# A change to a kernel

A Trainium2 kernel in Tile for eight cores. Each change is traced through the code before it is run; then its result is given, and at the end why.

## The inputs

From the reference program:

~~~python
kernel_name = 'mk_decoder_postln_d1_seqx_r8_d3d1ed'
~~~

The reference program's inputs, by name, type and shape, before any split over the cores:

~~~text
x: bfloat16 [64, 64, 256]
ctx_2048: bfloat16 [64, 64, 256]
L0_attn_qkv_w: bfloat16 [768, 256]
L0_attn_qkv_b: bfloat16 [768]
L0_attn_out_w: bfloat16 [256, 256]
L0_attn_out_b: bfloat16 [256]
L0_attn_alibi_slopes: bfloat16 [16]
L0_xattn_Wh: bfloat16 [2, 128, 128]
L0_xattn_wg_w: bfloat16 [256, 256]
L0_xattn_wo_w: bfloat16 [256, 256]
L0_xattn_gn_gamma: bfloat16 [256]
L0_xattn_gn_beta: bfloat16 [256]
L0_ffn_gate_w: bfloat16 [64, 256]
L0_ffn_experts_w1: bfloat16 [64, 176, 256]
L0_ffn_experts_w2: bfloat16 [64, 256, 176]
L0_ffn_shared_gate_up: bfloat16 [704, 256]
L0_ffn_shared_down: bfloat16 [256, 352]
~~~

## The kernel

This version passes the check below. Parts that the changes do not touch are left out, as marked.

~~~python
import contextlib
import functools
import math
import ml_dtypes
import numpy as np
import concourse.bass as bass
import concourse.tile as tile
from concourse import mybir
from concourse.libnrt import ArmIdentity, get_dma_mask_from_physical
AXES = ("core_a", "core_b", "hbm")
BF = mybir.dt.bfloat16
F32 = mybir.dt.float32
ALU = mybir.AluOpType
ACT = mybir.ActivationFunctionType
AX = mybir.AxisListType
NEG = -1.0e9
def input_shard_spec():
    return {
        "x": (AXES, None, None),
        "ctx_2048": (AXES, None, None),
        "L0_ffn_experts_w1": (AXES, None, None),
        "L0_ffn_experts_w2": (AXES, None, None),
    }
def _tables():
# ... lines 25 to 45 left out
    t2["later"] = np.tile(np.where((p[:, None] >= 64) & (idx_[None, :] < p[:, None] - 64), 1.0, 0.0), (1, 2))
    t2["wq"] = np.where((p[:, None] - 32) // 8 == 0, 1.0, np.tile(-idx_[None, :], (128, 2)))
# ... lines 48 to 56 left out
    D = np.where(expo[None] <= 0, gam[:, None, None] ** expo[None], 0.0)
    D = D / np.sqrt(D.sum(-1))[:, None, :] / math.sqrt(128.0)
# ... lines 59 to 70 left out
def kernel(tc, ins, outs):
    nc = tc.nc
    out = outs[0]
    GROUPS = [list(range(8))]
    tabs = _tables()
    dram = [nc.inline_tensor(tb, name="tbl%d" % i) for i, (tb, _) in enumerate(tabs)]
    with contextlib.ExitStack() as outer:
        cp = outer.enter_context(tc.sbuf_pool(name="const", bufs=1))
        wp = outer.enter_context(tc.sbuf_pool(name="work", bufs=2))
        early = contextlib.ExitStack()
        ep = early.enter_context(tc.sbuf_pool(name="early", bufs=1))
# ... lines 82 to 84 left out
        def ps(dt=F32):
            return pp.tile([128, 512 if dt == F32 else 1024], dt, name="ps", tag="ps")
        def pw(dt=F32):
            return pwp.tile([128, 2, 512 if dt == F32 else 1024], dt, name="pw", tag="pw")
        nc.scalar.preload_act_table_set("natural_log_exp_and_others")
        wall = cp.tile([128, 8, 5888], BF, name="wall")
        sall = cp.tile([128, 8, 64], F32, name="sall")
        x_sb = ep.tile([128, 4, 256], BF, name="x_sb", tag="g7")
        nc.sync.dma_start(out=x_sb[:], in_=ins["x"][:, :, :].rearrange("b (s t) d -> (b s) t d", t=4))
        Ts = [(cp if i in (0, 2, 3) else ep).tile([128, tb.shape[1]], BF if i < 3 else F32, name="T%d" % i) for i, (tb, _) in enumerate(tabs)]
        TO = {n: (i, a, b) for i, (_, o) in enumerate(tabs) for n, (a, b) in o.items()}
        def tb_(n):
            i, a, b = TO[n]
            return Ts[i][:, a:b]
        nc.scalar.dma_start(out=Ts[0][:], in_=dram[0][:, :])
        wqkv = ep.tile([128, 6, 256], BF, name="wqkv", tag="g12")
        nc.sync.dma_start(out=wqkv[:], in_=ins["L0_attn_qkv_w"][:, :].rearrange("(c p) h -> p c h", p=128))
        slop = ep.tile([128, 16], BF, name="slop")
        nc.scalar.dma_start(out=slop[:], in_=ins["L0_attn_alibi_slopes"][:].rearrange("(o n) -> o n", o=1).broadcast_to([128, 16]))
        rows = ep.tile([6, 128], BF, name="rows")
        nc.scalar.dma_start(out=rows[:], in_=ins["L0_attn_qkv_b"][:].rearrange("(m p) -> m p", p=128))
        nc.sync.dma_start(out=Ts[3][:], in_=dram[3][:, :])
        sl24 = ep.tile([56, 2], BF, name="sl24")
        nc.scalar.dma_start(out=sl24[32:56, :], in_=ins["L0_attn_alibi_slopes"][:].rearrange("(g n r) -> g n r", g=1, r=2).broadcast_to([3, 8, 2]))
        nc.sync.dma_start(out=Ts[1][:], in_=dram[1][:, :])
        RmX = ep.tile([128, 2, 128], BF, name="RmX")
# ... lines 111 to 113 left out
        orow = ep.tile([1, 256], BF, name="orow")
        nc.sync.dma_start(out=orow[:], in_=ins["L0_attn_out_b"][:].rearrange("(o n) -> o n", o=1))
        outw = ep.tile([128, 2, 256], BF, name="outw")
        nc.sync.dma_start(out=outw[:], in_=ins["L0_attn_out_w"][:, :].rearrange("(c p) h -> p c h", p=128))
        gate = ep.tile([64, 256], BF, name="gate")
        nc.sync.dma_start(out=gate[:], in_=ins["L0_ffn_gate_w"][:, :])
        ctx_sb = ep.tile([128, 4, 256], BF, name="ctx_sb")
        nc.sync.dma_start(out=ctx_sb[:], in_=ins["ctx_2048"][:, :, :].rearrange("(t b) s d -> (b s) t d", b=2))
        wh = ep.tile([128, 2, 128], BF, name="wh")
        nc.sync.dma_start(out=wh[:], in_=ins["L0_xattn_Wh"][:, :, :].rearrange("h d e -> d h e"))
        w1a = ep.tile([128, 8, 256], BF, name="w1a", tag="g4")
        w1b = ep.tile([96, 4, 256], BF, name="w1b")
# ... lines 126 to 129 left out
        w2n = ep.tile([128, 2, 8, 176], BF, name="w2n", tag="g6")
        for c in range(2):
            nc.sync.dma_start(out=w2n[:, c, :, :], in_=ins["L0_ffn_experts_w2"][:, c * 128:(c + 1) * 128, :].rearrange("a p i -> p a i"))
        wg = ep.tile([128, 2, 256], BF, name="wg")
        nc.sync.dma_start(out=wg[:], in_=ins["L0_xattn_wg_w"][:, :].rearrange("(c p) h -> p c h", p=128))
        wo = ep.tile([128, 2, 256], BF, name="wo")
        nc.sync.dma_start(out=wo[:], in_=ins["L0_xattn_wo_w"][:, :].rearrange("(c p) h -> p c h", p=128))
        gnb = ep.tile([128, 2, 256], BF, name="gnb")
        nc.sync.dma_start(out=gnb[:, 0, :], in_=ins["L0_xattn_gn_gamma"][:].rearrange("(o n) -> o n", o=1).broadcast_to([128, 256]))
        nc.sync.dma_start(out=gnb[:, 1, :], in_=ins["L0_xattn_gn_beta"][:].rearrange("(o n) -> o n", o=1).broadcast_to([128, 256]))
        sgu = ep.tile([128, 2, 3, 256], BF, name="sgu")
        sguv = ins["L0_ffn_shared_gate_up"]
        for g in range(2):
            nc.sync.dma_start(out=sgu[:, g, 0:2, :], in_=sguv[g * 352:g * 352 + 256, :].rearrange("(c p) h -> p c h", p=128))
            nc.sync.dma_start(out=sgu[0:96, g, 2, :], in_=sguv[g * 352 + 256:g * 352 + 352, :])
        sdn = ep.tile([128, 2, 352], BF, name="sdn")
        nc.sync.dma_start(out=sdn[:], in_=ins["L0_ffn_shared_down"][:, :].rearrange("(c p) i -> p c i", p=128))
        nc.sync.dma_start(out=Ts[2][:], in_=dram[2][:, :])
        ident = tb_("ident")
        ones = cp.tile([1, 128], BF, name="ones")
        nc.vector.memset(ones[:], 1.0)
        onec = cp.tile([128, 1], BF, name="onec")
        nc.vector.memset(onec[:], 1.0)
        vP = ep.tile([128, 4, 8, 64], BF, name="vP", tag="g5")
        nc.gpsimd.memset(vP[:], 0.0)
        eps = cp.tile([128, 2], F32, name="eps")
        nc.gpsimd.memset(eps[:, 0:1], 1e-5)
        nc.gpsimd.memset(eps[:, 1:2], 1e-3)
        mhalf = cp.tile([128, 1], F32, name="mhalf")
        nc.gpsimd.memset(mhalf[:], -0.5)
        ev = [0]
        def evac(out_ap, in_ap, eng=None):
            ev[0] += 1
            e = eng or ("v" if ev[0] % 2 else "s")
            if e == "v":
                nc.vector.tensor_copy(out_ap, in_ap)
            else:
                nc.scalar.copy(out_ap, in_ap)
        def trans(dst, s):
            np_ = s.shape[0]
            nc.tensor.transpose(dst, s, ident[0:np_, 0:np_])
        order = contextlib.ExitStack()
        order.enter_context(tc.manual_schedule(engines={mybir.EngineType.PE}))
        warm = ep.tile([128, 512], BF, name="warm", tag="g2")
        nc.vector.memset(warm[:], 0.0)
        wt = pw()
        for _ in range(6):
            nc.tensor.matmul(wt[:, 0], lhsT=warm[:, 0:128], rhs=warm[:], start=True, stop=True)
        xT = ep.tile([128, 2, 512], BF, name="xT", tag="g8")
        for c in range(2):
            t = ps(BF)
            for tt in range(4):
                trans(t[:, tt * 128:(tt + 1) * 128], x_sb[:, tt, c * 128:(c + 1) * 128])
            evac(xT[:, c].rearrange("p (n t) -> p t n", t=4), t[:, 0:512].rearrange("p (t n) -> p t n", t=4), "vs"[c])
        wqT = ep.tile([128, 2, 6, 128], BF, name="wqT", tag="g14")
        for mp in range(3):
            t = ps(BF)
            tv = t[:, 0:512].rearrange("p (c m n) -> p c m n", c=2, m=2)
            for m2 in range(2):
                for c in range(2):
                    trans(tv[:, c, m2], wqkv[:, mp * 2 + m2, c * 128:(c + 1) * 128])
            evac(wqT[:, :, mp * 2:mp * 2 + 2, :], tv, "vsv"[mp])
        t = ps(BF)
        trans(t[:, 0:6], rows[0:6, :])
        bcol = ep.tile([128, 6], F32, name="bcol")
        nc.vector.tensor_copy(bcol[:], t[:, 0:6])
        bvc = ep.tile([128, 2], BF, name="bvc")
        nc.vector.tensor_copy(bvc[:], t[:, 4:6])
        qbs = ep.tile([128, 2, 2], F32, name="qbs")
        nc.vector.tensor_tensor(qbs[:], bcol[:, 0:2].unsqueeze(2).to_broadcast([128, 2, 2]),
                                tb_("par").unsqueeze(1).to_broadcast([128, 2, 2]), ALU.mult)
        qE = ep.tile([128, 2, 8, 2, 64], BF, name="qE", tag="g3")
        kT = ep.tile([128, 2, 512], BF, name="kT", tag="g11")
# ... lines 203 to 221 left out
        wmine = cp.tile([128, 4, 1472], BF, name="wmine", tag="g0")
        nc.gpsimd.memset(wmine[:, :, 1216:1472], 0.0)
        def weights1(g, e_, one):
            m2 = slice(2 * g, 2 * g + 2)
            for hc in range(2):
                t = one(BF)
                for a in range(4):
                    trans(t[:, a * 128:(a + 1) * 128], w1a[:, 4 * g + a, hc * 128:(hc + 1) * 128])
                for m in range(2):
                    trans(t[:, 512 + m * 96:608 + m * 96], w1b[:, 2 * g + m, hc * 128:(hc + 1) * 128])
                evac(wmine[:, m2, hc * 352:hc * 352 + 256], t[:, 0:512].rearrange("p (m n) -> p m n", m=2), e_[hc])
                evac(wmine[:, m2, hc * 352 + 256:hc * 352 + 352], t[:, 512:704].rearrange("p (m n) -> p m n", m=2), e_[hc])
        def weights2(g, e_, one):
            m2 = slice(2 * g, 2 * g + 2)
            t0, t1 = one(BF), one(BF)
            for a in range(4):
                for c in range(2):
                    trans(t0[:, (a * 2 + c) * 128:(a * 2 + c + 1) * 128], w2n[:, c, 4 * g + a, 0:128])
            for m in range(2):
                for c in range(2):
                    for e2 in range(2):
                        nc.tensor.transpose(t1[64 * e2:64 * e2 + 48, m * 256 + c * 128:m * 256 + (c + 1) * 128], w2n[:, c, 4 * g + 2 * m + e2, 128:176],
                                            ident, tile_position=(0, 64 * e2))
            for m in range(2):
                evac(wmine[:, 2 * g + m, 704:1216], t0[:, m * 512:(m + 1) * 512], e_[0])
            for e2 in range(2):
                P = slice(64 * e2, 64 * e2 + 48)
                evac(wmine[P, m2, 1216:1472], t1[P, 0:512].rearrange("p (m n) -> p m n", m=2), e_[1])
        biasS = ep.tile([128, 4, 2, 64], BF, name="biasS")
        tmpS = ep.tile([128, 4, 2, 64], F32, name="tmpS", tag="g13")
        slv = slop[:].rearrange("p (c j r) -> p j c r", c=2, j=4)
        with tc.high_priority():
            for pr, eng in ((0, nc.vector), (1, nc.gpsimd)):
                P = slice(64 * pr, 64 * pr + 64)
# ... lines 256 to 258 left out
        P = slice(32, 56)
        v32 = ep.tile([56, 2, 64], F32, name="v32")
        lo32 = ep.tile([56, 2, 64], F32, name="lo32")
        hi = ep.tile([56, 2, 64], BF, name="hi")
# ... lines 263 to 269 left out
        mneg = ep.tile([128, 2, 4, 2, 4], BF, name="mneg")
# ... lines 271 to 285 left out
        PT = ep.tile([128, 4, 2, 2, 2, 2, 64], BF, name="PT", tag="g2")
        selm = tb_("selm").rearrange("p (j c b n) -> p j c b n", j=4, c=2, b=2)
        def scores_t(hf):
            tt_ = [ps() for jj in range(4)]
            for c in range(2):
                for b2 in range(2):
                    for bp in range(2):
                        b = hf * 4 + b2 * 2 + bp
                        for jj in range(4):
                            rp = slice(32 * jj, 32 * jj + 32)
                            o = tt_[jj][64 * bp:64 * bp + 64, (c * 2 + b2) * 128:(c * 2 + b2 + 1) * 128]
                            nc.tensor.matmul(o, lhsT=kT[rp, c, b * 64:(b + 1) * 64], rhs=qE[rp, c, b].rearrange("p r q -> p (r q)"),
                                             start=c == 0 and b2 == 0, stop=False, skip_group_check=True, tile_position=(32 * jj, 64 * bp))
            return tt_
        def row_max(hf):
            mt = ps(BF)
            nc.tensor.transpose(mt[0:32, 0:128], mneg[:, hf].rearrange("p j c b -> p (j c b)"), ident)
            with tc.high_priority():
                nc.vector.tensor_copy(RmX[0:32, hf, :], mt[0:32, 0:128])
        def soft(hf, tt_):
            for jj in range(4):
                for c in range(2):
                    for b2 in range(2):
                        nc.tensor.matmul(tt_[jj][:, (c * 2 + b2) * 128:(c * 2 + b2 + 1) * 128], lhsT=selm[:, jj, c, b2, :], rhs=RmX[:, hf, :], start=False, stop=True, skip_group_check=True)
                nc.scalar.activation(PT[:, jj, hf].rearrange("p c b r q -> p (c b r q)"), tt_[jj][:], ACT.Exp)
        y = cp.tile([128, 4, 256], BF, name="y")
# ... lines 312 to 322 left out
        vv = vP[:].rearrange("p (a b) j (r e d) -> p a b j r e d", a=2, r=2, e=2)
# ... lines 324 to 333 left out
        owT = ep.tile([128, 2, 256], BF, name="owT")
        gT = cp.tile([128, 2, 64], BF, name="gT")
# ... lines 336 to 348 left out
        brow = ep.tile([1, 256], BF, name="brow")
# ... lines 350 to 353 left out
        oT = ep.tile([128, 2, 8, 64], BF, name="oT", tag="g10")
        onesP = tb_("onesP").rearrange("p (r n) -> p r n", r=2)
        def pv_half(hf):
            db = [ps(), ps()]
            ob = [ps(), ps()]
            for par_ in range(2):
                for jj in range(4):
                    for bp in range(2):
                        P = slice(64 * bp, 64 * bp + 64)
# ... lines 363 to 366 left out
            for c in range(2):
                for b2 in range(2):
                    for par_ in range(2):
                        for jj in range(4):
                            for bp in range(2):
                                P = slice(64 * bp, 64 * bp + 64)
# ... lines 373 to 376 left out
            for bp in range(2):
                rc = wp.tile([128, 256], F32, name="rc")
                nc.scalar.activation(rc[:], db[bp][:, 0:256], ACT.Ln)
                nc.scalar.activation(rc[:], rc[:], ACT.Exp, scale=-1.0)
                nc.vector.tensor_tensor(oT[:, :, bass.ds(hf * 4 + bp, 2, 2), :], ob[bp][:, 0:256].rearrange("p (c b q) -> p c b q", c=2, b=2),
                                        rc[:].rearrange("p (c b q) -> p c b q", c=2, b=2), ALU.mult)
        pv_half(0)
        cT = ep.tile([128, 2, 512], BF, name="cT", tag="g12")
        t = pw(BF)
        for c in range(2):
            for tt in range(4):
                trans(t[:, c, tt * 128:(tt + 1) * 128], ctx_sb[:, tt, c * 128:(c + 1) * 128])
        for h in range(2):
            trans(t[:, h, 512:640], wh[:, h, :])
        evac(cT[:], t[:, :, 0:512], "v")
        whT = ep.tile([128, 2, 128], BF, name="whT")
        evac(whT[:], t[:, :, 512:640], "v")
        row_max(1)
        st1 = scores_t(1)
        soft(1, st1)
        zb = [ps(), ps()]
        zs = [zb[t // 2][:, (t % 2) * 256:(t % 2 + 1) * 256] for t in range(4)]
        for g in range(2):
            nc.tensor.matmul(zb[g][:], lhsT=ident, rhs=x_sb[:, 2 * g:2 * g + 2, :].rearrange("p t d -> p (t d)"), start=True, stop=False, skip_group_check=True)
            nc.tensor.matmul(zb[g][:], lhsT=ones[:], rhs=brow[:].unsqueeze(1).to_broadcast([1, 2, 256]), start=False, stop=False, skip_group_check=True)
        pv_half(1)
        K1 = ep.tile([128, 2, 512], BF, name="K1", tag="g14")
        t = pw()
        for h in range(2):
            nc.tensor.matmul(t[:, h], lhsT=wh[:, h, :], rhs=cT[:, h], start=True, stop=True)
        evac(K1[:], t[:], "s")
        oTf = oT[:].rearrange("p c b q -> p c (b q)")
        def stats(pieces, e, nm):
            res = []
            for g in range(0, 4, 2):
                mv = wp.tile([128, 2, 2], F32, name="mv" + nm)
                for i in range(2):
                    n = len(pieces[g + i])
                    st = wp.tile([128, n, 6], F32, name="st%d" % n)
                    for k_, p_ in enumerate(pieces[g + i]):
                        nc.vector.bn_stats(st[:, k_, :], p_)
                    nc.vector.bn_aggr(mv[:, i, :], st[:].rearrange("p n s -> p (n s)"))
                r = wp.tile([128, 2], F32, name="rstd" + nm)
                nc.scalar.activation(r[:], mv[:, :, 1], ACT.Ln, bias=eps[:, e:e + 1])
                nc.scalar.activation(r[:], r[:], ACT.Exp, scale=-0.5)
                res.append((mv, r))
            return res
        def negmr(mv, r, nm):
            m = wp.tile([128, 2], F32, name="nmr" + nm)
            nc.vector.scalar_tensor_tensor(m[:], mv[:, :, 0], -1.0, r[:], ALU.mult, ALU.mult)
            return m
        def layernorm(zs, o16, nm):
            for g, (mv, r) in enumerate(stats([[z] for z in zs], 0, nm)):
                m = negmr(mv, r, nm)
                nc.vector.tensor_scalar(o16[:, 2 * g, :], zs[2 * g], mv[:, 0, 0:1], r[:, 0:1], ALU.subtract, ALU.mult)
                nc.scalar.activation(o16[:, 2 * g + 1, :], zs[2 * g + 1], ACT.Identity, bias=m[:, 1:2], scale=r[:, 1:2])
        for t in range(4):
            for c in range(2):
                nc.tensor.matmul(zs[t], lhsT=oTf[:, c, t::4], rhs=owT[:, c], start=False, stop=c == 1, skip_group_check=True)
        K2 = ep.tile([128, 2, 512], BF, name="K2", tag="g3")
        t = pw()
        for h in range(2):
            nc.tensor.matmul(t[:, h], lhsT=whT[:, h, :], rhs=K1[:, h], start=True, stop=True)
        evac(K2[:], t[:], "s")
        x1b = ep.tile([128, 4, 256], BF, name="x1b")
        layernorm(zs, x1b, "1")
        x1T = ep.tile([128, 2, 4, 2, 64], BF, name="x1T", tag="g9")
        for c in range(2):
            t = ps(BF)
            for tt in range(4):
                trans(t[:, tt * 128:(tt + 1) * 128], x1b[:, tt, c * 128:(c + 1) * 128])
            tv = t[:, 0:512].rearrange("p (t h b s) -> p t h b s", t=4, h=2, b=4)
            for bh in range(2):
                evac(x1T[:, c, :, bh, :].rearrange("p b (s t) -> p t b s", t=4), tv[:, :, bh], "vs"[bh])
        smine = ep.tile([128, 64], F32, name="smine")
        sp = ps()
        for b in range(8):
            for h in range(2):
                nc.tensor.matmul(sp[64 * h:64 * h + 64, 0:64], lhsT=K2[:, h, b * 64:(b + 1) * 64], rhs=x1T[:, h, b % 4, b // 4, :],
                                 start=b == 0, stop=b == 7, skip_group_check=True, tile_position=(0, 64 * h))
        nc.vector.tensor_tensor(smine[:], sp[:, 0:64], tb_("dnT"), ALU.mult)
        cc.remote_dma_broadcast_einops(sall[:], smine[:], remote_sem=cc.sems[2], repeat="R p f -> S p R f")
        cc.wait_inc(cc.sems[2], 16, acquire=[sall[:]], block_collective=True)
        V = ep.tile([128, 2, 512], BF, name="V", tag="g13")
        t = pw()
        for b in range(8):
            for h in range(2):
                nc.tensor.matmul(t[64 * h:64 * h + 64, b // 4, (b % 4) * 128:(b % 4 + 1) * 128], lhsT=cT[:, h, b * 64:(b + 1) * 64], rhs=wh[:, h, :],
                                 start=b % 4 == 0, stop=True, skip_group_check=True, tile_position=(0, 64 * h))
        evac(V[:], t[:], "s")
        Wga = ep.tile([128, 4, 256], BF, name="Wga", tag="g12")
        Wgm = ep.tile([128, 4, 256], BF, name="Wgm", tag="g3")
        Wbt = ep.tile([128, 4, 256], BF, name="Wbt", tag="g14")
        for half in range(2):
            t = ps()
            for t2 in range(2):
                tt = half * 2 + t2
                for c in range(2):
                    nc.tensor.matmul(t[:, t2 * 256:(t2 + 1) * 256], lhsT=x1T[:, c, tt].rearrange("p h s -> p (h s)"), rhs=wg[:, c, :], start=t2 == 0 and c == 0, stop=c == 1, skip_group_check=True)
            nc.scalar.activation(Wga[:, half * 2:half * 2 + 2].rearrange("p t n -> p (t n)"), t[:], ACT.Relu)
        nc.vector.tensor_tensor(Wgm[:], Wga[:], gnb[:, 0, :].unsqueeze(1).to_broadcast([128, 4, 256]), ALU.mult)
        nc.vector.tensor_tensor(Wbt[:], Wga[:], gnb[:, 1, :].unsqueeze(1).to_broadcast([128, 4, 256]), ALU.mult)
        weights1(0, "vv", ps)
        weights2(0, "ss", ps)
        cc.remote_dma_broadcast_einops(wall[:, :, 0:2944], wmine[:, 0:2, :].rearrange("p m n -> p (m n)"), remote_sem=cc.sems[0], repeat="R p f -> S p R f")
        cc.wait_inc(cc.sems[0], 16, acquire=[wall[:, :, 0:2944]])
        def send1():
            cc.remote_dma_broadcast_einops(wall[:, :, 2944:5888], wmine[:, 2:4, :].rearrange("p m n -> p (m n)"), remote_sem=cc.sems[1], repeat="R p f -> S p R f")
            cc.wait_inc(cc.sems[1], 16, acquire=[wall[:, :, 2944:5888]])
            cctx.__exit__(None, None, None)
        early_ps.close()
        pa = outer.enter_context(tc.psum_pool(name="pa", bufs=1, reuse_waits="tile"))
        pr = outer.enter_context(tc.psum_pool(name="pr", bufs=4, reuse_waits="tile"))
        mid = contextlib.ExitStack()
        pc = mid.enter_context(tc.psum_pool(name="pc", bufs=1, reuse_waits="tile"))
        banks, turn = [pr] * 4, [0]
        def rot(dt=F32):
            turn[0] += 1
            pool = banks[turn[0] % len(banks)]
            return pool.tile([128, 512 if dt == F32 else 1024], dt, name="rot", tag="rot")
        ssum = ep.tile([128, 64], F32, name="ssum")
        nc.vector.tensor_reduce(ssum[:], sall[:].rearrange("p r f -> p f r"), axis=AX.X, op=ALU.add)
        AT = ep.tile([128, 64], BF, name="AT")
        sneg = ep.tile([128, 64], F32, name="sneg")
        nc.vector.tensor_scalar(sneg[:], ssum[:], -1.0, 1.0, ALU.mult, ALU.max)
        nc.vector.tensor_tensor(AT[:], ssum[:], sneg[:], ALU.max)
        ob = pc.tile([128, 2, 2, 2, 128], F32, name="ob")
        for g in range(2):
            for bh in range(2):
                for h in range(2):
                    P = slice(64 * h, 64 * h + 64)
                    nc.tensor.matmul(ob[64 * bh:64 * bh + 64, h, g], lhsT=AT[P, :], rhs=V[P, bh, g * 256:(g + 1) * 256], start=g == 0, stop=True, skip_group_check=True, tile_position=(64 * h, 64 * bh))
        sguT = cp.tile([128, 2, 2, 352], BF, name="sguT")
        sdT = cp.tile([128, 3, 256], BF, name="sdT")
        def shared_weights():
            for hc in range(2):
                t = rot(BF)
                for g in range(2):
                    for k in range(3):
                        n = 128 if k < 2 else 96
                        trans(t[:, g * 352 + k * 128:g * 352 + k * 128 + n], sgu[0:n, g, k, hc * 128:(hc + 1) * 128])
                    nc.scalar.copy(sguT[:, hc, g], t[:, g * 352:g * 352 + 352])
            t = rot(BF)
            tv = t[:, 0:768].rearrange("p (k h) -> p k h", k=3)
            for k in range(3):
                n = 128 if k < 2 else 96
                for c in range(2):
                    trans(tv[0:n, k, c * 128:(c + 1) * 128], sdn[:, c, k * 128:k * 128 + n])
                nc.scalar.copy(sdT[0:n, k], tv[0:n, k])
        G = ep.tile([128, 4, 256], BF, name="G", tag="g11")
        dg = ep.tile([128, 4, 128], BF, name="dg", tag="Rm")
        def half_stats(pieces, e, nm):
            mv = wp.tile([128, 2, 2], F32, name="mv" + nm)
            for i in range(2):
                st = wp.tile([128, 6], F32, name="st")
                nc.vector.bn_stats(st[:], pieces[i])
                nc.vector.bn_aggr(mv[:, i, :], st[:])
            r = wp.tile([128, 2], F32, name="rstd" + nm)
            nc.scalar.activation(r[:], mv[:, :, 1], ACT.Ln, bias=eps[:, e:e + 1])
            nc.scalar.activation(r[:], r[:], ACT.Exp, scale=-0.5)
            return mv, r
        for g in range(2):
            mv, r = half_stats([ob[:, :, g, i] for i in range(2)], 1, "g")
            for i in range(2):
                t = 2 * g + i
                nc.vector.scalar_tensor_tensor(G[:, t].rearrange("p (h e) -> p h e", h=2), ob[:, :, g, i], mv[:, i, 0:1], Wgm[:, t].rearrange("p (h e) -> p h e", h=2), ALU.subtract, ALU.mult)
            for i in range(2):
                nc.vector.tensor_scalar(dg[:, 2 * g + i, :], ident, r[:, i:i + 1], None, ALU.mult)
        GT = ep.tile([128, 2, 2, 4, 64], BF, name="GT", tag="g8")
        GTf = GT[:].rearrange("p c h b s -> p c (h b s)")
        x2b = cp.tile([128, 4, 256], BF, name="x2b")
        x2T = cp.tile([128, 2, 2, 2, 128], BF, name="x2T")
        zs = [pa.tile([128, 2, 256], F32, name="z", tag="acc%d" % g) for g in range(2)]
        for g in range(2):
            nc.tensor.matmul(zs[g][:].rearrange("p i d -> p (i d)"), lhsT=ident, rhs=x1b[:, 2 * g:2 * g + 2, :].rearrange("p t d -> p (t d)"), start=True, stop=False, skip_group_check=True)
        gts = []
        for g in range(2):
            t = rot()
            for i in range(2):
                for c in range(2):
                    nc.tensor.matmul(t[:, (c * 2 + i) * 128:(c * 2 + i + 1) * 128], lhsT=Wbt[:, 2 * g + i, c * 128:c * 128 + 128], rhs=ident, start=i == 0 and c == 0, stop=False, skip_group_check=True)
            gts.append(t)
        weights1(1, "ss", rot)
        for g in range(2):
            t = gts[g]
# ... lines 562 to 564 left out
            for c in range(2):
                evac(GT[:, c, :, 2 * g:2 * g + 2, :].rearrange("p h b s -> p b h s"), t[:, c * 256:(c + 1) * 256].rearrange("p (b h s) -> p b h s", b=2, h=2), ("ss", "vs")[g][c])
        for g in range(2):
            z = zs[g]
            for i in range(2):
                for c in range(2):
                    nc.tensor.matmul(z[:, i], lhsT=GTf[:, c, 2 * g + i::4], rhs=wo[:, c, :], start=False, stop=c == 1, skip_group_check=True)
        weights2(1, "ss", rot)
        send1()
        shared_weights()
        for g in range(2):
            z = zs[g]
            mv, r = half_stats([z[:, i] for i in range(2)], 0, "2")
            m = wp.tile([128, 1], F32, name="nmr2")
            nc.vector.scalar_tensor_tensor(m[:], mv[:, 1, 0:1], -1.0, r[:, 1:2], ALU.mult, ALU.mult)
            nc.scalar.activation(x2b[:, 2 * g + 1, :], z[:, 1], ACT.Identity, bias=m[:], scale=r[:, 1:2])
            nc.vector.tensor_scalar(x2b[:, 2 * g, :], z[:, 0], mv[:, 0, 0:1], r[:, 0:1], ALU.subtract, ALU.mult)
        comb = cp.tile([128, 4, 64], BF, name="comb")
        mk = cp.tile([128, 4, 64], BF, name="mk")
        rk = cp.tile([128, 4, 64], BF, name="rk")
        cmax = cp.tile([1, 2, 4], F32, name="cmax")
        dp = outer.enter_context(tc.tile_pool(name="scratch", bufs=1, space=bass.MemoryType.DRAM))
        rts = [dp.tile([128, 2, 128], BF, name="rt%d" % g) for g in range(2)]
        lts, m8s, ees, rtb = {}, {}, {}, {}
        def x2_t(g):
            t = rot(BF)
            for c in range(2):
                for i in range(2):
                    trans(t[:, (c * 2 + i) * 128:(c * 2 + i + 1) * 128], x2b[:, 2 * g + i, c * 128:(c + 1) * 128])
            evac(x2T[:, g].rearrange("p c i n -> p (c i n)"), t[:, 0:512], "vs"[g])
        def logits(g):
            lt = rot()
            lts[g] = lg = lt[:, 0:128].rearrange("p (i e) -> p i e", i=2)
            for i in range(2):
                for c in range(2):
                    nc.tensor.matmul(lg[:, i], lhsT=x2T[:, g, c, i, :], rhs=gT[:, c, :], start=i == 0 and c == 0, stop=c == 1, skip_group_check=True)
            m8s[g] = m8 = wp.tile([128, 2, 8], F32, name="m8")
            for i in range(2):
                nc.vector.max(m8[:, i, :], lg[:, i])
            nc.vector.tensor_tensor(mk[:, 2 * g:2 * g + 2], lg, m8[:, :, 5:6].to_broadcast([128, 2, 64]), ALU.is_ge)
            nm = wp.tile([128, 2], F32, name="nm8")
            nc.vector.tensor_scalar(nm[:], m8[:, :, 0], -1.0, None, ALU.mult)
            ees[g] = ee = wp.tile([128, 2, 64], F32, name="ee")
            for i in range(2):
                nc.scalar.activation(ee[:, i], lg[:, i], ACT.Exp, bias=nm[:, i:i + 1])
        def ranks(g):
            mkf = mk[:, 2 * g:2 * g + 2].rearrange("p i e -> p (i e)")
            rtb[g] = rt = rot()
            nc.tensor.matmul(rt[:, 0:128], lhsT=tb_("tri"), rhs=mkf, start=True, stop=True, skip_group_check=True)
            nc.tensor.matmul(rt[:, 128:256], lhsT=mkf, rhs=tb_("tri"), start=False, stop=True, skip_group_check=True)
            nc.tensor.matmul(rt[0:1, 256:384], lhsT=onec[:], rhs=mkf, start=False, stop=True, skip_group_check=True)
            nc.vector.tensor_copy(rk[:, 2 * g:2 * g + 2].rearrange("p i e -> p (i e)"), rt[:, 0:128])
        def weights(g):
            ee = ees[g]
            nc.vector.tensor_tensor(ee[:], ee[:], mk[:, 2 * g:2 * g + 2], ALU.mult)
            sm = wp.tile([128, 2], F32, name="sm")
            nc.vector.tensor_reduce(sm[:], ee[:], axis=AX.X, op=ALU.add)
            nc.vector.reciprocal(sm[:], sm[:])
            nc.vector.tensor_tensor(comb[:, 2 * g:2 * g + 2], ee[:], sm[:].unsqueeze(2).to_broadcast([128, 2, 64]), ALU.mult)
        def publish(g):
            RT = wp.tile([128, 2, 128], BF, name="RT")
            nc.scalar.copy(RT[:, 0, :], rtb[g][:, 128:256])
            ct = rot(BF)
            trans(ct[:, 0:128], comb[:, 2 * g:2 * g + 2].rearrange("p i e -> p (i e)"))
            nc.scalar.copy(RT[:, 1, :], ct[:, 0:128])
            nc.sync.dma_start(out=rts[g][:], in_=RT[:])
            nc.vector.tensor_reduce(cmax[:, g, :], rtb[g][0:1, 256:384].rearrange("p (i q e) -> p q i e", i=2, q=4), axis=AX.XY, op=ALU.max)
# ... lines 632 to 635 left out
        def build_sel(gr, rk_, x):
            g, q = gr
            sel = fp.tile([128, 2, 32, 16], BF, name="sel" + x, bufs=1 if x else 3)
            nc.vector.tensor_tensor(sel[:], iota.unsqueeze(1).to_broadcast([128, 2, 32, 16]),
                              rk_[:, 2 * g:2 * g + 2, 16 * q:16 * q + 16].unsqueeze(2).to_broadcast([128, 2, 32, 16]), ALU.is_equal)
            return sel
        def load_ranks(gr, x):
            g, q = gr
            rb = fp.tile([128, 8, 2, 128], BF, name="rb" + x, bufs=1 if x else 2)
            src = rts[g][:].rearrange("(i q k j) w n -> q i k (j w n)", i=2, q=4, k=2)[q]
            for i in range(2):
                for k in range(2):
                    p = 64 * i + 32 * k
                    nc.sync.dma_start(out=rb[p:p + 32].rearrange("p j w n -> p (j w n)"), in_=src[i, k].unsqueeze(0).to_broadcast([32, 2048]))
            return rb
        def sel_t(gr, rb, r, x):
            st = fp.tile([128, 8, 128], BF, name="selT" + x, bufs=1 if x else 2)
            nc.vector.scalar_tensor_tensor(st[:], rb[:, :, 0, :], slot[:, r:r + 1], rb[:, :, 1, :], ALU.is_equal, ALU.mult)
            return st
        def gather(gr, sel, x):
            g, q = gr
            xg = fp.tile([128, 2, 16, 2, 32], BF, name="xg" + x, bufs=1 if x else 2)
            for hc in range(2):
                for i in range(2):
                    t = rot()
                    nc.tensor.matmul(t[:], lhsT=x2b[:, 2 * g + i, hc * 128:(hc + 1) * 128], rhs=sel[:, i].rearrange("p s e -> p (s e)"), start=True, stop=True)
                    evac(xg[:, hc, :, i, :], t[:].rearrange("p (s e) -> p e s", s=32), "vs"[(hc + i) % 2])
            return xg
        def w_of(q, e):
            return w1v[:, e // 2, q, :]
        def up_main(gr, xg, x):
            q = gr[1]
            hA = fp.tile([128, 16, 64], BF, name="hA" + x, bufs=1 if x else 2)
            for half in range(2):
                t = rot()
                for k in range(8):
                    e = half * 8 + k
                    for hc in range(2):
                        o = hc * 352 + (e % 2) * 128
                        nc.tensor.matmul(t[:, k * 64:(k + 1) * 64], lhsT=w_of(q, e)[:, o:o + 128], rhs=xg[:, hc, e].rearrange("p i s -> p (i s)"),
                                         start=k == 0 and hc == 0, stop=hc == 1, skip_group_check=True)
                nc.scalar.activation(hA[:, half * 8:half * 8 + 8, :].rearrange("p e n -> p (e n)"), t[:], ACT.Silu)
            return hA
        def up_tail(gr, xg, x):
            q = gr[1]
            hB = fp.tile([128, 8, 64], BF, name="hB" + x, bufs=1 if x else 2)
            t = rot()
            for k in range(8):
                for hc in range(2):
                    for e2 in range(2):
                        o = hc * 352 + 256 + e2 * 48
                        nc.tensor.matmul(t[64 * e2:64 * e2 + 64, k * 64:(k + 1) * 64], lhsT=w_of(q, 2 * k)[:, o:o + 64], rhs=xg[:, hc, 2 * k + e2].rearrange("p i s -> p (i s)"),
                                         start=k == 0 and hc == 0, stop=hc == 1, skip_group_check=True, tile_position=(0, 64 * e2))
            nc.scalar.activation(hB[:].rearrange("p e n -> p (e n)"), t[:], ACT.Silu)
            return hB
        def down(gr, hA, hB, x):
            q = gr[1]
            ys = fp.tile([128, 4, 2, 256], BF, name="ys" + x, bufs=1 if x else 2)
            t = [[rot(), rot()] for kh in range(2)]
            for kk in range(4):
                for e2 in range(2):
                    for kp in range(2):
                        for i in range(2):
                            e = kp * 8 + kk * 2 + e2
                            p = 64 * i + 32 * kp
                            nc.tensor.matmul(t[kk // 2][e2][p:p + 32, kk % 2 * 256:(kk % 2 + 1) * 256], lhsT=hA[:, e, i * 32:(i + 1) * 32], rhs=w_of(q, e)[:, 704 + e2 * 256:960 + e2 * 256],
                                             start=kk % 2 == 0, stop=False, skip_group_check=True, tile_position=(0, p))
            for kk in range(4):
                for kp in range(2):
                    for i in range(2):
                        for e2 in range(2):
                            k = kp * 4 + kk
                            p = 64 * i + 32 * kp
                            P = slice(64 * e2, 64 * e2 + 48)
                            nc.tensor.matmul(t[kk // 2][e2][p:p + 32, kk % 2 * 256:(kk % 2 + 1) * 256], lhsT=hB[P, k, i * 32:(i + 1) * 32], rhs=w_of(q, 2 * k)[P, 1216:1472],
                                             start=False, stop=True, skip_group_check=True, tile_position=(64 * e2, p))
                if kk % 2:
                    for e2 in range(2):
                        evac(ys[:, kk - 1:kk + 1, e2, :], t[kk // 2][e2][:].rearrange("p (k n) -> p k n", k=2), "vs"[e2])
            return ys
        def combine(gr, st, ys, last=False):
            g = gr[0]
            for j in range(8):
                for i in range(2):
                    P = slice(64 * i, 64 * i + 64)
                    nc.tensor.matmul(acc[i][:, g], lhsT=st[P, j, :], rhs=ys[P, j // 2, j % 2, :], start=False, stop=last and j == 7, skip_group_check=True, tile_position=(64 * i, 0))
        def routed(grs, rk_, r, x="", extra={}):
            sels, rbs = {}, {}
            def prep(n):
                if n < len(grs):
                    sels[n] = build_sel(grs[n], rk_, x)
            def prep2(n):
                if n < len(grs):
                    rbs[n] = load_ranks(grs[n], x)
            prep(0)
            yield
            xg = gather(grs[0], sels[0], x)
            yield
            prep2(0)
            prep(1)
            yield
            prev = None
            for n, gr in enumerate(grs):
                for f in extra.get(n, ()):
                    f()
                hA = up_main(gr, xg, x)
                nxg = gather(grs[n + 1], sels[n + 1], x) if n + 1 < len(grs) else None
                prep(n + 2)
                prep2(n + 1)
                hB = up_tail(gr, xg, x)
                xg = nxg
                st = sel_t(gr, rbs[n], r, x)
                ys = down(gr, hA, hB, x)
                if prev:
                    combine(*prev)
                prev = (gr, st, ys)
                yield
            combine(*prev)
            yield
        hss = {}
        def shared_up(g, k):
            n = 128 if k < 2 else 96
            p_ = rot()
            for gu in range(2):
                for hc in range(2):
                    nc.tensor.matmul(p_[0:n, gu * 256:(gu + 1) * 256], lhsT=sguT[:, hc, gu, k * 128:k * 128 + n], rhs=x2T[:, g, hc].rearrange("p i n -> p (i n)"),
                                     start=gu == 0 and hc == 0, stop=hc == 1, skip_group_check=True)
            sg = fp.tile([128, 256], BF, name="sg")
            nc.scalar.activation(sg[0:n], p_[0:n, 0:256], ACT.Silu)
            hss[g, k] = hs_ = fp.tile([128, 256], BF, name="hs", bufs=3)
            nc.vector.tensor_tensor(hs_[0:n], sg[0:n], p_[0:n, 256:512], ALU.mult)
        def residual(g):
            for i in range(2):
                nc.tensor.matmul(acc[i][:, g], lhsT=ident, rhs=x2b[:, 2 * g + i, :], start=g == 0, stop=False, skip_group_check=True)
        def shared_down(g, k):
            n = 128 if k < 2 else 96
            for i in range(2):
                nc.tensor.matmul(acc[i][:, g], lhsT=hss[g, k][0:n, i * 128:(i + 1) * 128], rhs=sdT[0:n, k, :], start=False, stop=False, skip_group_check=True)
        mid.close()
        early.close()
        pr2 = outer.enter_context(tc.psum_pool(name="pr2", bufs=2, reuse_waits="tile"))
        banks.extend([pr2] * 2)
        fp = outer.enter_context(tc.sbuf_pool(name="ffn", bufs=2, reuse_waits="tile"))
        part = functools.partial
        extra = {1: [part(residual, 0), part(residual, 1), part(shared_up, 0, 0), part(shared_up, 0, 1)],
                 2: [part(shared_down, 0, 0), part(shared_down, 0, 1), part(shared_up, 0, 2), part(shared_up, 1, 0)],
                 3: [part(shared_down, 0, 2), part(shared_down, 1, 0), part(shared_up, 1, 1)],
                 4: [part(shared_down, 1, 1), part(shared_up, 1, 2)], 5: [part(shared_down, 1, 2)]}
        steps = routed([(g, 2 * qh + q) for qh in range(2) for g in range(2) for q in range(2)], rk, 0, "", extra)
        x2_t(0)
        logits(0)
        x2_t(1)
        ranks(0)
        next(steps)
        logits(1)
        next(steps)
        weights(0)
        ranks(1)
        publish(0)
        acc = [pa.tile([128, 2, 256], F32, name="acc%d" % i, tag="acc%d" % i) for i in range(2)]
        weights(1)
        next(steps)
        yall = cp.tile([128, 8, 1024], BF, name="yall", tag="g0")
        for n in range(7):
            next(steps)
            if n == 0:
                publish(1)
                nc.gpsimd.memset(yall[:], 0.0)
        order.close()
        c1 = cp.tile([1, 1], F32, name="c1")
        nc.vector.tensor_reduce(c1[:], cmax[:], axis=AX.XY, op=ALU.max)
        ci = cp.tile([1, 9], mybir.dt.int32, name="ci")
# ... lines 808 to 810 left out
        with tc.If(call > 32, preferred_fallthrough_block=False):
            rkx = [fp.tile([128, 4, 64], BF, name="rkx%d" % r, bufs=1) for r in range(3)]
            for r in range(3):
                nc.vector.tensor_scalar(rkx[r][:], rk[:], -32.0 * (r + 1), None, ALU.add)
            for g in range(2):
                for q in range(4):
                    cq = nc.values_load(ci[:, g * 4 + q:g * 4 + q + 1], min_val=0, max_val=128)
                    with tc.If(cq > 32):
                        for _ in routed([(g, q)], rkx[0], 1, "x"):
                            pass
                    with tc.If(cq > 64):
                        for r in range(1, 3):
                            for _ in routed([(g, q)], rkx[r], r + 1, "x"):
                                pass
        ov = out[:, :, :].rearrange("(r b) (s t) d -> (b s) r t d", r=8, t=4)
        def ln3(g):
            mv = wp.tile([128, 2, 2], F32, name="mv3")
            r = wp.tile([128, 2], F32, name="rstd3")
            for i in range(2):
                st = wp.tile([128, 6], F32, name="st3")
                nc.vector.bn_stats(st[:], acc[i][:, g])
                nc.vector.bn_aggr(mv[:, i, :], st[:])
            nc.vector.tensor_scalar(r[:], mv[:, :, 1], 1e-5, None, ALU.add)
            nc.gpsimd.tensor_tensor(r[:], r[:], mhalf[:].to_broadcast([128, 2]), ALU.pow)
            m = wp.tile([128, 1], F32, name="nmr3")
            nc.vector.scalar_tensor_tensor(m[:], mv[:, 1, 0:1], -1.0, r[:, 1:2], ALU.mult, ALU.mult)
            nc.scalar.activation(y[:, 2 * g + 1, :], acc[1][:, g], ACT.Identity, bias=m[:], scale=r[:, 1:2])
            nc.vector.tensor_scalar(y[:, 2 * g, :], acc[0][:, g], mv[:, 0, 0:1], r[:, 0:1], ALU.subtract, ALU.mult)
        def send(g, go, wait):
            H = slice(512 * g, 512 * g + 512)
            for arm in tc.SwitchCoreId([mybir.EngineType.Pool], n=128):
# ... lines 842 to 844 left out
                for t in go:
                    T = slice(256 * t, 256 * t + 256)
# ... lines 847 to 862 left out
~~~

## The check

Each version is built for the chip and then run in the instruction-level simulator with its race detector on. The run must end, and the outputs must be finite and agree with the reference within bounds. A version can fail by a data race, a semaphore race, a deadlock, NaN or inf, wrong values, a read of memory that it has not written, or a refusal by the build. The simulator fills memory that was never written with NaN and refuses most reads of bytes that still belong to an earlier tile. Tile gives a tile its slot at its first write; tiles of one tag take their slots in the order in which the code first writes them, while other ready work may be reordered; a deadlock over slots is found when the kernel is built. The race detector takes semaphore waits and drains, with what follows from them, as order. Queue order serves between TensorE's matmuls and transposes, except in the row-tile case below; on another engine it does not order a compute instruction's write after an earlier compute instruction's read, whatever the distance. It also counts as data races, when nothing orders them, two engines on one PSUM bank and 32-partition quadrant, reads included; two matmuls from different row tiles of one tiling mode into one bank and quadrant; and two Pool instructions in which different Q7 cores both read or both write the same 16 partitions, the cores being counted from each operand's start partition. A wait on an engine's compute instruction covers its earlier compute instructions. Most reads of SBUF or PSUM bytes last written under another tensor's name are refused, padding included.

## Change 1, to the kernel above

~~~diff
--- before.py
+++ after.py
@@ -404,7 +404,13 @@
         t = pw()
         for h in range(2):
             nc.tensor.matmul(t[:, h], lhsT=wh[:, h, :], rhs=cT[:, h], start=True, stop=True)
-        evac(K1[:], t[:], "s")
+        for h in range(2):
+            evac(K1[:, h], t[:, h], "vs"[h])
+        K2 = ep.tile([128, 2, 512], BF, name="K2", tag="g3")
+        t = pw()
+        for h in range(2):
+            nc.tensor.matmul(t[:, h], lhsT=whT[:, h, :], rhs=K1[:, h], start=True, stop=True)
+        evac(K2[:], t[:], "s")
         oTf = oT[:].rearrange("p c b q -> p c (b q)")
         def stats(pieces, e, nm):
             res = []
@@ -433,11 +439,6 @@
         for t in range(4):
             for c in range(2):
                 nc.tensor.matmul(zs[t], lhsT=oTf[:, c, t::4], rhs=owT[:, c], start=False, stop=c == 1, skip_group_check=True)
-        K2 = ep.tile([128, 2, 512], BF, name="K2", tag="g3")
-        t = pw()
-        for h in range(2):
-            nc.tensor.matmul(t[:, h], lhsT=whT[:, h, :], rhs=K1[:, h], start=True, stop=True)
-        evac(K2[:], t[:], "s")
         x1b = ep.tile([128, 4, 256], BF, name="x1b")
         layernorm(zs, x1b, "1")
         x1T = ep.tile([128, 2, 4, 2, 64], BF, name="x1T", tag="g9")
@@ -463,7 +464,7 @@
             for h in range(2):
                 nc.tensor.matmul(t[64 * h:64 * h + 64, b // 4, (b % 4) * 128:(b % 4 + 1) * 128], lhsT=cT[:, h, b * 64:(b + 1) * 64], rhs=wh[:, h, :],
                                  start=b % 4 == 0, stop=True, skip_group_check=True, tile_position=(0, 64 * h))
-        evac(V[:], t[:], "s")
+        evac(V[:], t[:], "v")
         Wga = ep.tile([128, 4, 256], BF, name="Wga", tag="g12")
         Wgm = ep.tile([128, 4, 256], BF, name="Wgm", tag="g3")
         Wbt = ep.tile([128, 4, 256], BF, name="Wbt", tag="g14")
@@ -474,9 +475,8 @@
                 for c in range(2):
                     nc.tensor.matmul(t[:, t2 * 256:(t2 + 1) * 256], lhsT=x1T[:, c, tt].rearrange("p h s -> p (h s)"), rhs=wg[:, c, :], start=t2 == 0 and c == 0, stop=c == 1, skip_group_check=True)
             nc.scalar.activation(Wga[:, half * 2:half * 2 + 2].rearrange("p t n -> p (t n)"), t[:], ACT.Relu)
-        nc.vector.tensor_tensor(Wgm[:], Wga[:], gnb[:, 0, :].unsqueeze(1).to_broadcast([128, 4, 256]), ALU.mult)
-        nc.vector.tensor_tensor(Wbt[:], Wga[:], gnb[:, 1, :].unsqueeze(1).to_broadcast([128, 4, 256]), ALU.mult)
-        weights1(0, "vv", ps)
+        nc.gpsimd.tensor_tensor(Wbt[:], Wga[:], gnb[:, 1, :].unsqueeze(1).to_broadcast([128, 4, 256]), ALU.mult)
+        weights1(0, "ss", ps)
         weights2(0, "ss", ps)
         cc.remote_dma_broadcast_einops(wall[:, :, 0:2944], wmine[:, 0:2, :].rearrange("p m n -> p (m n)"), remote_sem=cc.sems[0], repeat="R p f -> S p R f")
         cc.wait_inc(cc.sems[0], 16, acquire=[wall[:, :, 0:2944]])
@@ -500,6 +500,7 @@
         sneg = ep.tile([128, 64], F32, name="sneg")
         nc.vector.tensor_scalar(sneg[:], ssum[:], -1.0, 1.0, ALU.mult, ALU.max)
         nc.vector.tensor_tensor(AT[:], ssum[:], sneg[:], ALU.max)
+        nc.vector.tensor_tensor(Wgm[:], Wga[:], gnb[:, 0, :].unsqueeze(1).to_broadcast([128, 4, 256]), ALU.mult)
         ob = pc.tile([128, 2, 2, 2, 128], F32, name="ob")
         for g in range(2):
             for bh in range(2):
@@ -508,15 +509,16 @@
                     nc.tensor.matmul(ob[64 * bh:64 * bh + 64, h, g], lhsT=AT[P, :], rhs=V[P, bh, g * 256:(g + 1) * 256], start=g == 0, stop=True, skip_group_check=True, tile_position=(64 * h, 64 * bh))
         sguT = cp.tile([128, 2, 2, 352], BF, name="sguT")
         sdT = cp.tile([128, 3, 256], BF, name="sdT")
-        def shared_weights():
+        def shared_w1():
             for hc in range(2):
-                t = rot(BF)
+                t = fill(BF)
                 for g in range(2):
                     for k in range(3):
                         n = 128 if k < 2 else 96
                         trans(t[:, g * 352 + k * 128:g * 352 + k * 128 + n], sgu[0:n, g, k, hc * 128:(hc + 1) * 128])
                     nc.scalar.copy(sguT[:, hc, g], t[:, g * 352:g * 352 + 352])
-            t = rot(BF)
+        def shared_w2():
+            t = fill(BF)
             tv = t[:, 0:768].rearrange("p (k h) -> p k h", k=3)
             for k in range(3):
                 n = 128 if k < 2 else 96
@@ -569,16 +571,20 @@
             for i in range(2):
                 for c in range(2):
                     nc.tensor.matmul(z[:, i], lhsT=GTf[:, c, 2 * g + i::4], rhs=wo[:, c, :], start=False, stop=c == 1, skip_group_check=True)
-        weights2(1, "ss", rot)
+        mid.close()
+        pr2 = outer.enter_context(tc.psum_pool(name="pr2", bufs=2, reuse_waits="tile"))
+        def fill(dt=F32):
+            return pr2.tile([128, 512 if dt == F32 else 1024], dt, name="rot", tag="rot")
+        weights2(1, "ss", fill)
         send1()
-        shared_weights()
-        for g in range(2):
-            z = zs[g]
-            mv, r = half_stats([z[:, i] for i in range(2)], 0, "2")
-            m = wp.tile([128, 1], F32, name="nmr2")
-            nc.vector.scalar_tensor_tensor(m[:], mv[:, 1, 0:1], -1.0, r[:, 1:2], ALU.mult, ALU.mult)
-            nc.scalar.activation(x2b[:, 2 * g + 1, :], z[:, 1], ACT.Identity, bias=m[:], scale=r[:, 1:2])
-            nc.vector.tensor_scalar(x2b[:, 2 * g, :], z[:, 0], mv[:, 0, 0:1], r[:, 0:1], ALU.subtract, ALU.mult)
+        with tc.high_priority():
+            for g in range(2):
+                z = zs[g]
+                mv, r = half_stats([z[:, i] for i in range(2)], 0, "2")
+                m = wp.tile([128, 1], F32, name="nmr2")
+                nc.vector.scalar_tensor_tensor(m[:], mv[:, 1, 0:1], -1.0, r[:, 1:2], ALU.mult, ALU.mult)
+                nc.scalar.activation(x2b[:, 2 * g + 1, :], z[:, 1], ACT.Identity, bias=m[:], scale=r[:, 1:2])
+                nc.vector.tensor_scalar(x2b[:, 2 * g, :], z[:, 0], mv[:, 0, 0:1], r[:, 0:1], ALU.subtract, ALU.mult)
         comb = cp.tile([128, 4, 64], BF, name="comb")
         mk = cp.tile([128, 4, 64], BF, name="mk")
         rk = cp.tile([128, 4, 64], BF, name="rk")
@@ -719,7 +725,7 @@
                 for i in range(2):
                     P = slice(64 * i, 64 * i + 64)
                     nc.tensor.matmul(acc[i][:, g], lhsT=st[P, j, :], rhs=ys[P, j // 2, j % 2, :], start=False, stop=last and j == 7, skip_group_check=True, tile_position=(64 * i, 0))
-        def routed(grs, rk_, r, x="", extra={}):
+        def routed(grs, rk_, r, x="", extra={}, after={}):
             sels, rbs = {}, {}
             def prep(n):
                 if n < len(grs):
@@ -731,24 +737,23 @@
             yield
             xg = gather(grs[0], sels[0], x)
             yield
-            prep2(0)
             prep(1)
-            yield
             prev = None
             for n, gr in enumerate(grs):
                 for f in extra.get(n, ()):
                     f()
                 hA = up_main(gr, xg, x)
+                for f in after.get(n, ()):
+                    f()
+                prep2(n)
                 nxg = gather(grs[n + 1], sels[n + 1], x) if n + 1 < len(grs) else None
                 prep(n + 2)
-                prep2(n + 1)
                 hB = up_tail(gr, xg, x)
                 xg = nxg
-                st = sel_t(gr, rbs[n], r, x)
                 ys = down(gr, hA, hB, x)
                 if prev:
                     combine(*prev)
-                prev = (gr, st, ys)
+                prev = (gr, sel_t(gr, rbs[n], r, x), ys)
                 yield
             combine(*prev)
             yield
@@ -771,35 +776,33 @@
             n = 128 if k < 2 else 96
             for i in range(2):
                 nc.tensor.matmul(acc[i][:, g], lhsT=hss[g, k][0:n, i * 128:(i + 1) * 128], rhs=sdT[0:n, k, :], start=False, stop=False, skip_group_check=True)
-        mid.close()
         early.close()
-        pr2 = outer.enter_context(tc.psum_pool(name="pr2", bufs=2, reuse_waits="tile"))
-        banks.extend([pr2] * 2)
         fp = outer.enter_context(tc.sbuf_pool(name="ffn", bufs=2, reuse_waits="tile"))
         part = functools.partial
         extra = {1: [part(residual, 0), part(residual, 1), part(shared_up, 0, 0), part(shared_up, 0, 1)],
                  2: [part(shared_down, 0, 0), part(shared_down, 0, 1), part(shared_up, 0, 2), part(shared_up, 1, 0)],
                  3: [part(shared_down, 0, 2), part(shared_down, 1, 0), part(shared_up, 1, 1)],
                  4: [part(shared_down, 1, 1), part(shared_up, 1, 2)], 5: [part(shared_down, 1, 2)]}
-        steps = routed([(g, 2 * qh + q) for qh in range(2) for g in range(2) for q in range(2)], rk, 0, "", extra)
-        x2_t(0)
-        logits(0)
-        x2_t(1)
-        ranks(0)
+        steps = routed([(g, 2 * qh + q) for qh in range(2) for g in range(2) for q in range(2)], rk, 0, "", extra, {0: [part(publish, 0)], 1: [part(publish, 1)]})
+        with tc.high_priority():
+            x2_t(0)
+            logits(0)
+            x2_t(1)
+            ranks(0)
+            next(steps)
+            logits(1)
+        shared_w1()
         next(steps)
-        logits(1)
-        next(steps)
+        ranks(1)
+        shared_w2()
+        banks.extend([pr2] * 2)
         weights(0)
-        ranks(1)
-        publish(0)
+        weights(1)
         acc = [pa.tile([128, 2, 256], F32, name="acc%d" % i, tag="acc%d" % i) for i in range(2)]
-        weights(1)
-        next(steps)
         yall = cp.tile([128, 8, 1024], BF, name="yall", tag="g0")
         for n in range(7):
             next(steps)
             if n == 0:
-                publish(1)
                 nc.gpsimd.memset(yall[:], 0.0)
         order.close()
         c1 = cp.tile([1, 1], F32, name="c1")
~~~

### Trace

1. Hunks in order.
 - K1 is evacuated in two halves, by Vector then Scalar. K2 (tag g3) and its `pw()` move ahead of the output projection.
 - V's evacuation goes to Vector.
 - `Wbt` (g14) goes to gpsimd, `weights1(0)` evacuates with "ss", and `Wgm` (g3) moves after `AT`.
 - `shared_weights` is split into `shared_w1` and `shared_w2`, drawing from `fill`.
 - `mid.close()` and `pr2` move before `weights2(1)`. The x2 normalisation gets high priority.
 - `routed` gains `after`, loses one yield, loads ranks after `up_main`, and calls `sel_t` after `combine`.
 - `early.close()` and `fp` stay in place. The head of the FFN is reordered, `shared_w1/2` are called there, and `publish` moves into `after`.

2. K1/K2. `t = pw()` is [128, 2, 512] F32, 4096 bytes, so each h is one bank. Vector reads bank h=0 and Scalar bank h=1: no shared bank. K2's matmuls need `whT` (evacuated before `row_max(1)`) and K1, both written by then. Tag g3 is first written qE, K2, Wgm before and after. qE's last reader, `scores_t(1)`, precedes K2 on PE. The moved `pw()` takes its turn in the same tag, and each such tile is evacuated without needing a later matmul. No cycle.

3. Wbt on Pool. Its operands Wga, gnb and Wbt are all SBUF, so the no-PSUM rule for GpSimd holds. Every operand starts at partition 0, so each core stays on its own 16 partitions. Slot g14 was K1's, written by Vector and Scalar and read by K2's matmuls; Tile orders the new write after those. `gts` reads Wbt through PE behind a semaphore. The later broadcast has no byte in common with it.

4. Wgm. It now follows `AT` on Vector. Its first reader is the G loop, further down the code. Slot g3 frees when the `sp` matmuls have read K2, which `ssum` already depends on through the broadcast. Wga (g12) and gnb stay live in `ep`. Closed.

5. PSUM. `pa` has tags acc0 and acc1, 2 banks; `pr` has 4; `ob` is 2·2·2·128 F32 = 4096 bytes, 2 banks: 8 in all. After `mid.close()`, pr2's two banks replace `ob`. The last reads of ob are the G loop's, traced before the close, so the new tiles wait on them by tile. `fill` is bound before `weights2(1)` calls it, and before `shared_w1` does. `weights2(1)` takes both pr2 slots; `shared_w1` takes two more turns and `shared_w2` one. Each earlier tile is released by Scalar copies which need no later PE work.

6. `rtb[0]`, held longer. Is there a slot deadlock? Until `banks.extend`, all rot tiles come from pr's 4 slots. `ranks(0)` holds one slot and `logits(1)` another, and the four gather tiles take their slots after them. The third gather tile needs one of the four slots released, and rtb[0] may still be held. Its readers are the rk copy plus `publish(0)`'s `nc.scalar.copy(RT[:, 0, :], ...)` and the cmax reduce, traced only after `up_main`. PE alone is under `manual_schedule`; these readers are on Scalar and Vector, and need only `ranks(0)` and a free RT slot (`wp` bufs=2, first use). They are ready work and can be placed while PE waits. In the earlier code it was held likewise: with 6 banks in turn, `ranks(1)` came six turns after `ranks(0)`, before `publish(0)`. lt(1) is read by max, is_ge and Exp, none waiting on a later matmul. No cycle.

7. `rtb[1]` until n=1. `ranks(1)` takes its slot after the gather tiles. `up_main(0)`, ct, gather, `up_tail` and `down` follow before `publish(1)`. Its copy of `rtb[1]` again depends on `ranks(1)` and the second RT slot, not on a later matmul. Closed likewise.

8. `routed` by hand. The list is (0,0), (0,1), (1,0), (1,1), then q=2,3.
 - n=0: `up_main`, `publish(0)`, `prep2(0)` reads rts[0], after its DMA in code.
 - n=1: `publish(1)` runs, and rts[1] is first read at n=2.
 - Both `weights(g)` precede the loop, so comb is written before its transpose.
 - `prep(2)` at n=0 needs rk of g=1, written in `ranks(1)`.
 - n=7: `prep2(7)`, `nxg` None.
 
 Yields were 3+8+1 and are 2+8+1; the nexts before the loop were 3 and are 2. Seven more again end with n=6, so any remaining consumer sees the same position. With `x`, `after` is empty and `prep2(n)` still precedes `sel_t`.

9. `sel_t` after `combine`. selT has two slots; n's tile waits for n-2's `combine`, issued at n-1. rb(n) is written before `sel_t(n)` reads it, under the same name. residual at n=1 starts acc before `combine` of n=0; acc's tiles are traced after the z reads, on the same tags.

10. `sgu` and `sdn` after `early.close()`. `sgu = ep.tile(...)` and `sdn = ep.tile(...)` live in `early`, yet `shared_w1()` is now called after `early.close()` and after `fp` opens. Can fp tiles destroy them first? Before `shared_w1`, only sel of n=0 is traced in fp; before `shared_w2`, also xg and sel of n=1. In order of first use sel takes 3·2048 = 6144 bytes and xg 2·4096 = 8192, ending near 14 KiB of the pool. Before sgu, ep holds at least x_sb 2048, wqkv 3072, outw 1024, ctx 2048, w1a 4096, w1b 2048, w2n 5632, wg, wo and gnb 1024 each, RmX, gate and wh 512 each, over 22 KiB. If both pools are laid out in that order from one base, those first tiles miss sgu and sdn. The later fp tiles that could overlap (hA, rb, hB, ys) descend from `up_main` or from `publish`; hA, hB and ys come from matmuls after `shared_w2` on PE.

11. Does the close itself end the tile? A release depends on all accessors of the tile and is generated after tracing, which would count the late transposes too. rb's DMA, if it overlaps, would then wait for them. Should the builder instead freeze the tile at close, it would refuse or leave a hole; no printed line decides that, so the risk stays open rather than found.

12. Weighing. Slots, banks, publication order and step counts close. The riskiest access is `sgu[0:n, g, k, ...]` in `shared_w1` after `early.close()`; the accessor-based release and the early fp tiles' offsets speak for it, with a use-after-close refusal or stale read as the alternative. The forecast is a pass, with moderate confidence.

Verdict before the run: it passes the check (chance of passing: 56 in 100).

### Result

The version deadlocked.

~~~text
concourse.bass_interp.DeadlockException: Deadlock detected!
Core 0, ins I-1051, BassTilePoolBoundary (release boundary of pool early) from kernel.py::779 deadlocked waiting for instruction I-1139, InstMatmult from kernel.py::170 to complete in instruction I-1051
Core 0, ins I-1051, BassTilePoolBoundary (release boundary of pool early) from kernel.py::779 deadlocked waiting for instruction I-1143, InstMatmult from kernel.py::170 to complete in instruction I-1051
Core 0, ins I-1051, BassTilePoolBoundary (release boundary of pool early) from kernel.py::779 deadlocked waiting for instruction I-7854, BassTileRelease from test.py::544 to start in instruction I-1051
Core 0, ins I-1052, BassTilePoolBoundary (alloc boundary of pool ffn) from kernel.py::780 deadlocked waiting for instruction I-1051, BassTilePoolBoundary (release boundary of pool early) from kernel.py::779 to start in instruction I-1052
Core 0, ins I-1087, InstTensorTenso
~~~

## Trying a fix

I-1051, the release boundary of early at kernel.py::779, waits for I-1139 and I-1143, matmuls of `trans` at line 170, and tile release I-7854. I-1052, the ffn alloc boundary, waits for I-1051. The last line is cut. After `early.close()`, only `shared_w1` and `shared_w2` still read printed `ep` tiles: sgu and sdn. PE keeps code order, and `gather` stands before `shared_w2`. Gather needs sel from `fp`; `fp` needs early's release; that needs the sdn transposes behind gather: a cycle. The change set it off by calling `shared_w2()` there. Both numbers are likely such transposes. Repair: every early reader before the close and the first `fp` tile after it. Moving only `shared_w2` leaves sgu read past the close; moving both tiles to `cp` costs 3776 bytes.

~~~diff
--- before.py
+++ after.py
@@ -777,6 +777,4 @@
             for i in range(2):
                 nc.tensor.matmul(acc[i][:, g], lhsT=hss[g, k][0:n, i * 128:(i + 1) * 128], rhs=sdT[0:n, k, :], start=False, stop=False, skip_group_check=True)
-        early.close()
-        fp = outer.enter_context(tc.sbuf_pool(name="ffn", bufs=2, reuse_waits="tile"))
         part = functools.partial
         extra = {1: [part(residual, 0), part(residual, 1), part(shared_up, 0, 0), part(shared_up, 0, 1)],
@@ -790,10 +788,13 @@
             x2_t(1)
             ranks(0)
-            next(steps)
             logits(1)
         shared_w1()
+        shared_w2()
+        early.close()
+        fp = outer.enter_context(tc.sbuf_pool(name="ffn", bufs=2, reuse_waits="tile"))
+        with tc.high_priority():
+            next(steps)
         next(steps)
         ranks(1)
-        shared_w2()
         banks.extend([pr2] * 2)
         weights(0)
~~~

All printed early readers now precede the close, and none of them needs `fp`, so both boundaries can complete before gather. The generator reaches `fp` only at its first `next`. Turns of `rot` and `fill` keep their order, and no pool grows. What remains is the hold on rtb[0] and rtb[1] until `publish`, whose readers need no later matmul, and any race the deadlock hid. A pass is likelier than not. Chance of passing: 76 in 100.

The patched version passed the check.

The run confirms that the cycle is gone; it was not run on a chip. "costs 3776 bytes" is wrong: `sgu` takes 3072 and `sdn` 1408, 4480 together. The patch cures the fault. It gives up part of the intended filling: `shared_w2` no longer stands behind the gather on PE, and the first `sel` waits for both helpers. That `shared_w1` had to move too is not proven. No printed place needs the same mending.

## Why change 1 failed

A pool's release covers every access to its tiles, reads included, wherever it is traced, and the next pool in that space allocates only after it. The message's two boundary waits show both. A late reader may therefore not stand behind a user of the next pool on an engine that keeps code order, as PE does under `manual_schedule`.

The original kernel called `shared_weights()` well before `early.close()`, so these reads came ahead of the first `fp` write.

On a chip. The build stops while the instructions are being ordered, so no program exists and nothing reaches a chip.

The trace in hindsight. Steps 10 and 11 found the right place and drew the wrong conclusion. Step 10 asked whether "those first tiles miss sgu and sdn" by offset, assuming that only overlapping bytes make `fp` wait; the message shows a wait between whole pools.

Step 11 said the release "would count the late transposes too", but made only `rb`'s DMA wait. The code alone showed the rest of the path: `shared_w1()`, `next(steps)`, `ranks(1)`, `shared_w2()` after `early.close()`, with `rhs=sel[:, i]` in the second `next`. Its other branch, a builder that freezes the tile or refuses, was not what happened.

Step 10 also misplaced sel of n=1: `prep(1)` follows the second `yield`, so it is traced after `shared_w2()`. Step 12's "Slots, banks, publication order and step counts close" left the pool boundary out, and it counted "the accessor-based release" in favour of a pass, when that release is one side of the cycle. The conclusion of steps 6 and 7, that there is no slot cycle, holds in the patched version, which keeps the same `rot` order and passes.

To carry over. When a change moves reads of a pool's tiles past that pool's close, list what each late reader waits for, by data, by slots and by code order on a manually ordered engine. If any of that needs the next pool in the same space, the release and the allocation wait on each other, whatever the byte offsets of the first tiles.
